# A change to a kernel

A Trainium2 kernel in Tile for eight cores. Each change is traced through the code before it is run; then its result is given, and at the end why.

## The reference

~~~python
import numpy as np
import jax
import jax.numpy as jnp
def _softmax(x, axis=-1):
    return jax.nn.softmax(x, axis=axis)
def _gelu(x):
    return jax.nn.gelu(x, approximate=True)
def _silu(x):
    return jax.nn.silu(x)
def _sigmoid(x):
    return jax.nn.sigmoid(x)
def _layernorm(x, axis=-1, eps=1e-05):
    m = jnp.mean(x, axis=axis, keepdims=True)
    v = jnp.var(x, axis=axis, keepdims=True)
    return (x - m) / jnp.sqrt(v + eps)
def _scatter_add(tgt, idx, src, axis=0):
    return tgt.at[idx].add(src)
def _segment_sum(src, seg, n):
    return jax.ops.segment_sum(src, seg, n)
kernel_name = 'mk_adj_preln_d2_adj_r2_608ef7'
def setup_float32(seed: int=0):
    np.random.seed(seed)
    _w = jnp.asarray
    def _rec_inputs():
        import jax
        import jax.numpy as jnp
        _gk = jax.random.key(0)
        x = -0.0002928 + 1 * jax.random.normal(jax.random.fold_in(_gk, 1), (4096, 256), jnp.float32)
        _a = jax.random.bernoulli(jax.random.fold_in(_gk, 2), 0.000976562, (4096, 4096))
        _a = jnp.logical_or(_a, jnp.swapaxes(_a, -1, -2))
        _a = jnp.logical_or(_a, jnp.eye(4096, dtype=bool))
        _af = _a.astype(jnp.float32)
        adj = _af
        return (x, adj)
    x, adj = _rec_inputs()
    def _L0_gnn_setup():
        import jax, jax.numpy as jnp
        import numpy as np
        N = 4096
        D = 256
        L = 2
        NEG_SLOPE = 0.01
        def _gat_layer(x, W, adj):
            proj = x @ W
            Wh, Ws = jnp.split(proj, 2, axis=-1)
            scores = Wh @ Ws.T
            a = jax.nn.softmax(scores, axis=-1) * adj
            out = a @ Wh
            out = out + x
            return jax.nn.leaky_relu(out, NEG_SLOPE)
        key = jax.random.key(0)
        k1, k2, k3 = jax.random.split(key, 3)
        inputs = jax.random.normal(k1, (N, D), dtype=jnp.float32)
        adj = jax.random.randint(k2, (N, N), 0, 2).astype(jnp.float32)
        W_stack = jax.random.normal(k3, (L, D, 2 * D), dtype=jnp.float32) * (1.0 / np.sqrt(D))
        return {'inputs': inputs, 'adj': adj, 'W_stack': W_stack}
    _L0_gnn_all = _L0_gnn_setup()
    _L0_gnn_in = {k: v for k, v in _L0_gnn_all.items() if k in ('W_stack',)}
    del _L0_gnn_all
    def _L1_gnn_setup():
        import jax, jax.numpy as jnp
        import numpy as np
        N = 4096
        IN_C = 256
        OUT_C = 256
        key = jax.random.key(0)
        k1, k2, k3 = jax.random.split(key, 3)
        adj_matrix = jax.random.uniform(k1, (N, N), dtype=jnp.float32)
        x = jax.random.uniform(k2, (N, IN_C), dtype=jnp.float32)
        weight = jax.random.uniform(k3, (IN_C, OUT_C), dtype=jnp.float32) / 4 - 0.125
        return {'x': x, 'adj_matrix': adj_matrix, 'weight': weight}
    _L1_gnn_all = _L1_gnn_setup()
    _L1_gnn_in = {k: v for k, v in _L1_gnn_all.items() if k in ('weight',)}
    del _L1_gnn_all
    return {'x': x, 'adj': adj, 'L0_gnn_W_stack': _L0_gnn_in['W_stack'], 'L1_gnn_weight': _L1_gnn_in['weight']}
def reference_float32(x, adj, L0_gnn_W_stack, L1_gnn_weight):
    import jax
    import jax.numpy as jnp
    def _L0_gnn_ref(inputs, adj, W_stack):
        import jax, jax.numpy as jnp
        import numpy as np
        N = 4096
        D = 256
        L = 2
        NEG_SLOPE = 0.01
        def _gat_layer(x, W, adj):
            proj = x @ W
            Wh, Ws = jnp.split(proj, 2, axis=-1)
            scores = Wh @ Ws.T
            a = jax.nn.softmax(scores, axis=-1) * adj
            out = a @ Wh
            out = out + x
            return jax.nn.leaky_relu(out, NEG_SLOPE)
        x = inputs
        for l in range(W_stack.shape[0]):
            x = _gat_layer(x, W_stack[l], adj)
        return x
    def _L1_gnn_ref(x, adj_matrix, weight):
        import jax, jax.numpy as jnp
        import numpy as np
        N = 4096
        IN_C = 256
        OUT_C = 256
        n = adj_matrix.shape[0]
        deg = jnp.sum(adj_matrix, axis=1)
        dinv = (deg + 1.0) ** (-0.5)
        aug = dinv[:, None] * (adj_matrix + jnp.eye(n, dtype=adj_matrix.dtype)) * dinv[None, :]
        return jax.nn.relu(aug @ x @ weight)
    h = jnp.maximum(_layernorm(x, axis=-1), 0.0)
    x = x + _L0_gnn_ref(h, adj, L0_gnn_W_stack)
    h = jnp.maximum(_layernorm(x, axis=-1), 0.0)
    x = x + _L1_gnn_ref(h, adj, L1_gnn_weight)
    return x
_drawn_inputs = setup_float32
def setup_float32(seed=0):
    import zlib
    import numpy as np
    out = dict(_drawn_inputs(seed))
    spreads = {}
    factors = {'L0_gnn_W_stack': 3.848}
    for name, (base, spread) in spreads.items():
        noise = np.random.default_rng([zlib.crc32(name.encode()), seed]).standard_normal(out[name].shape)
        drawn = base * np.exp(spread * noise) if base else spread * noise
        out[name] = jnp.asarray(drawn.astype(out[name].dtype))
    for name, factor in factors.items():
        out[name] = (out[name] * factor).astype(out[name].dtype)
    return out
def setup_inputs():
    return {k: jnp.asarray(v).astype(jnp.bfloat16) for k, v in setup_float32(0).items()}
def reference(**inputs):
    out = reference_float32(**{k: v.astype(jnp.float32) for k, v in inputs.items()})
    return jax.tree.map(lambda v: v.astype(jnp.bfloat16), out)
~~~

## The kernel

This version passes the check below.

~~~python
from contextlib import ExitStack
import concourse.bass as bass
import concourse.tile as tile
from concourse import mybir
BF = mybir.dt.bfloat16
HF = mybir.dt.float16
F32 = mybir.dt.float32
AF = mybir.ActivationFunctionType
ALU = mybir.AluOpType
AX = mybir.AxisListType
ET = mybir.EngineType
N, D, R, T = 4096, 256, 8, 4
P = 128
EPS = 1e-5
SLOPE = 0.01
def input_shard_spec():
    rows = (("core_a", "core_b", "hbm"), None)
    return {"x": rows, "adj": rows}
def kernel(tc, ins, outs):
    nc = tc.nc
    out = outs[0]
    with ExitStack() as es_:
        pool = lambda name, bufs: es_.enter_context(tc.sbuf_pool(name=name, bufs=bufs))
        pspool = lambda name, bufs: es_.enter_context(tc.psum_pool(name=name, bufs=bufs))
        const, keep, work, ework = pool("const", 1), pool("keep", 1), pool("work", 2), pool("ework", 3)
        adjp, small = pool("adjp", 3), pool("small", 3)
        ps_s, ps_t, ps_o, ps_m = pspool("ps_s", 4), pspool("ps_t", 2), pspool("ps_o", 1), pspool("ps_m", 1)
        kv = [[keep.tile([P, R, 512], HF, name=f"kv{l}_{c}") for c in range(T)] for l in range(2)]
        gg = [keep.tile([P, R, D], HF, name=f"gg{c}") for c in range(T)]
        og = [keep.tile([P, R, D], BF, name=f"og{c}") for c in range(T)]
        cc = es_.enter_context(tc.collective(
            replica_groups=[list(range(R))], shared_outs=[a[:] for a in (*kv[0], *kv[1], *gg, *og)], sems=16,
        ))
        es_.enter_context(tc.manual_schedule(engines={ET.PE, ET.DVE, ET.Activation, ET.Pool, ET.SP}))
        nc.scalar.preload_act_table_set("natural_log_exp_and_others")
        x0 = keep.tile([P, T, D], BF, name="x0")
        nc.sync.dma_start(out=x0[:], in_=ins["x"].rearrange("(t p) d -> p t d", p=P))
        wst = [const.tile([P, 2, 512], BF, name=f"wst{l}") for l in range(2)]
        wv = ins["L0_gnn_W_stack"].rearrange("l (k p) e -> l p k e", p=P)
        nc.sync.dma_start(out=wst[0][:], in_=wv[0])
        adj = [None] * T
        def load_adj(t):
            adj[t] = adjp.tile([P, N], BF, name="adj")
            nc.sync.dma_start(out=adj[t][:], in_=ins["adj"][t * P:(t + 1) * P, :])
        load_adj(0)
        zw = const.tile([P, 512], BF, name="zw")
        nc.vector.memset(zw[:], 0.0)
        ident = const.tile([P, P], BF, name="ident")
        nc.gpsimd.memset(ident[:], 0.0)
        nc.gpsimd.affine_select(
            out=ident[:], in_=ident[:], compare_op=ALU.not_equal, fill=1.0, base=0,
            pattern=[[-1, P]], channel_multiplier=1,
        )
        identh = const.tile([P, P], HF, name="identh")
        nc.vector.tensor_copy(identh[:], ident[:])
        eps_t = const.tile([P, 1], F32, name="eps_t")
        nc.vector.memset(eps_t[:], EPS)
        warm = ps_m.tile([P, 512], F32, name="misc")
        for _ in range(12):
            nc.tensor.matmul(warm[:], zw[:, 0:P], zw[:], start=True, stop=True)
        at = [[keep.tile([P, R, P], BF, name=f"at{t}_{c}") for c in range(T)] for t in range(T)]
        resid = [[keep.tile([P, D], HF, name=f"res{l}_{t}") for t in range(T)] for l in range(2)]
        xr = [keep.tile([P, D], F32, name=f"xr{t}") for t in range(T)]
        qt = [[keep.tile([P, 2, P], HF, name=f"qt{l}_{t}") for t in range(T)] for l in range(2)]
        gown = [keep.tile([P, D], HF, name=f"gown{t}") for t in range(T)]
        dinv = keep.tile([P, T], F32, name="dinv")
        ldinv = keep.tile([P, T], F32, name="ldinv")
        deg = keep.tile([P, T], F32, name="deg")
        def ln_scale(srcs, extra=None):
            n = len(srcs)
            mv = small.tile([P, n, 2], F32, name=f"ln_mv{n}")
            for i, src in enumerate(srcs):
                st = small.tile([P, 6], F32, name="ln_st")
                nc.vector.bn_stats(out=st[:], in_=src)
                nc.vector.bn_aggr(out=mv[:, i, :], in_=st[:])
            lv = small.tile([P, n], F32, name=f"ln_lv{n}")
            nc.scalar.activation(out=lv[:], in_=mv[:, :, 1], func=AF.Ln, bias=eps_t[:])
            sc = small.tile([P, n], F32, name=f"ln_sc{n}")
            nc.scalar.activation(out=sc[:], in_=lv[:], func=AF.Exp, scale=-0.5)
            if extra is not None:
                sc2 = small.tile([P, n], F32, name="ln_sc2")
                nc.vector.tensor_tensor(out=sc2[:], in0=sc[:], in1=extra, op=ALU.mult)
                sc = sc2
            nb = small.tile([P, n], F32, name=f"ln_nb{n}")
            nc.vector.scalar_tensor_tensor(out=nb[:], in0=mv[:, :, 0], scalar=-1.0, in1=sc[:], op0=ALU.mult, op1=ALU.mult)
            return sc, nb
        def bcast(dst, src, sem):
            inc = cc.remote_dma_broadcast_einops(dst[:], src[:], remote_sem=cc.sems[sem], repeat="R p f -> S p R f")
            cc.wait_inc(cc.sems[sem], inc, acquire=[dst[:]])
        def proj_a(l, t):
            tp = ps_m.tile([P, 2, P], HF, name="misc")
            for k in range(2):
                nc.tensor.transpose(tp[:, k, :], resid[l][t][:, k * P:(k + 1) * P], identh[:])
            hT = work.tile([P, 2, P], HF, name="hT")
            nc.vector.tensor_copy(hT[:], tp[:])
            return hT
        def proj_b(l, t, hT):
            pj = ps_m.tile([P, 512], F32, name="misc")
            for k in range(2):
                nc.tensor.matmul(pj[:, 0:D], hT[:, k, :], wst[l][:, k, 0:D], start=k == 0, stop=k == 1)
            for m in range(2):
                for k in range(2):
                    nc.tensor.matmul(
                        pj[:, D + m * P:D + (m + 1) * P], wst[l][:, k, D + m * P:D + (m + 1) * P], hT[:, k, :],
                        start=k == 0, stop=k == 1,
                    )
            snd = work.tile([P, 512], HF, name="snd")
            nc.scalar.activation(out=snd[:], in_=pj[:], func=AF.Copy)
            bcast(kv[l][t], snd, l * T + t)
            return snd
        def proj_c(l, t, snd):
            tq = ps_m.tile([P, 2, P], HF, name="misc")
            for k in range(2):
                nc.tensor.transpose(tq[:, k, :], snd[:, k * P:(k + 1) * P], identh[:])
            nc.vector.tensor_copy(qt[l][t][:], tq[:])
        def adj_tr(t, c):
            tp = ps_t.tile([P, R, P], BF, name="tp")
            for r in range(R):
                o = r * 512 + c * P
                nc.tensor.transpose(tp[:, r, :], adj[t][:, o:o + P], ident[:])
            nc.scalar.activation(out=at[t][c][:], in_=tp[:], func=AF.Copy)
        def ln0(ts):
            sc, nb = ln_scale([x0[:, t, :] for t in ts])
            for i, t in enumerate(ts):
                nc.scalar.activation(
                    out=resid[0][t][:], in_=x0[:, t, :], func=AF.Relu, scale=sc[:, i:i + 1], bias=nb[:, i:i + 1]
                )
        ln0([0])
        hT = proj_a(0, 0)
        ln0([1, 2, 3])
        snd = proj_b(0, 0, hT)
        for t in range(1, T):
            hT = proj_a(0, t)
            proj_c(0, t - 1, snd)
            snd = proj_b(0, t, hT)
        proj_c(0, T - 1, snd)
        load_adj(1)
        nc.sync.dma_start(out=wst[1][:], in_=wv[1])
        wg = const.tile([P, 2, D], BF, name="wg")
        nc.sync.dma_start(out=wg[:], in_=ins["L1_gnn_weight"].rearrange("(k p) e -> p k e", p=P))
        load_adj(2)
        def degree_ops(t):
            da = work.tile([P, 512], F32, name="da")
            yield lambda: nc.gpsimd.tensor_tensor(out=da[:], in0=adj[t][:, 0:512], in1=adj[t][:, 512:1024], op=ALU.add)
            for b in range(2, 8):
                yield lambda b=b: nc.gpsimd.tensor_tensor(
                    out=da[:], in0=da[:], in1=adj[t][:, b * 512:(b + 1) * 512], op=ALU.add
                )
            for w in (256, 128):
                yield lambda w=w: nc.gpsimd.tensor_tensor(out=da[:, 0:w], in0=da[:, 0:w], in1=da[:, w:2 * w], op=ALU.add)
            yield lambda: nc.vector.reduce_sum(deg[:, t:t + 1], da[:, 0:P], axis=AX.X)
        st = {}
        def s_stage(l, t, c):
            s = [ps_s.tile([P, 512], F32, name="s") for _ in range(2)]
            if (l, t) not in st:
                st[l, t] = dict(nm=small.tile([P, T], F32, name="nm"), ls=small.tile([P, 2 * T], F32, name="ls"), obs=[], n=0)
            d = st[l, t]
            i = d["n"]
            d["n"] += 1
            nm = d["nm"]
            hm = small.tile([P, 2], F32, name="hm")
            for h in range(2):
                for k in range(2):
                    nc.tensor.matmul(
                        s[h][:], qt[l][t][:, k, :],
                        kv[l][c][:, h * 4:(h + 1) * 4, D + k * P:D + (k + 1) * P], start=k == 0, stop=k == 1,
                    )
                nc.vector.reduce_max(hm[:, h:h + 1], s[h][:], axis=AX.X, negate=True)
            nc.vector.tensor_tensor(out=nm[:, i:i + 1], in0=hm[:, 0:1], in1=hm[:, 1:2], op=ALU.min)
            e = [ework.tile([P, 512], HF, name=f"e{h}") for h in range(2)]
            for h in range(2):
                nc.scalar.activation(
                    out=e[h][:], in_=s[h][:], func=AF.Exp, bias=nm[:, i:i + 1], accum_out=d["ls"][:, h * T + i:h * T + i + 1]
                )
            return e
        def t_stage(l, t, c, e):
            tp = ps_t.tile([P, R, P], HF, name="tp")
            for r in range(R):
                nc.tensor.transpose(tp[:, r, :], e[r // 4][:, (r % 4) * P:(r % 4 + 1) * P], identh[:])
            pt = ework.tile([P, R, P], HF, name="pt")
            nc.vector.tensor_tensor(out=pt[:], in0=tp[:], in1=at[t][c][:], op=ALU.mult)
            return pt
        def o_stage(l, t, c, pt):
            o = ps_o.tile([P, D], F32, name="o")
            for r in range(R):
                nc.tensor.matmul(o[:], pt[:, r, :], kv[l][c][:, r, 0:D], start=r == 0, stop=r == R - 1)
            obs = st[l, t]["obs"]
            if len(obs) < T - 1:
                ob = work.tile([P, D], F32, name=f"ob{len(obs)}")
                nc.scalar.activation(out=ob[:], in_=o[:], func=AF.Copy)
                obs.append(ob)
                return None
            return o
        def weights_a(l, t):
            d = st[l, t]
            d["nmin"] = small.tile([P, 1], F32, name="nmin")
            nc.vector.tensor_reduce(out=d["nmin"][:], in_=d["nm"][:], axis=AX.X, op=ALU.min)
            d["w"] = small.tile([P, 2, T], F32, name="w")
            for h in range(2):
                nc.scalar.activation(out=d["w"][:, h, :], in_=d["nm"][:], func=AF.Exp, scale=-1.0, bias=d["nmin"][:])
        def weights_b(l, t):
            d = st[l, t]
            junk = small.tile([P, 2 * T], F32, name="junk")
            lt = small.tile([P, 1], F32, name="lt")
            nc.vector.scalar_tensor_tensor(
                out=junk[:], in0=d["w"][:].rearrange("p h c -> p (h c)"), scalar=1.0, in1=d["ls"][:],
                op0=ALU.mult, op1=ALU.mult, accum_out=lt[:],
            )
            rl = small.tile([P, 1], F32, name="rl")
            nc.vector.reciprocal(rl[:], lt[:])
            wl = small.tile([P, T], F32, name="wl")
            nc.vector.tensor_scalar(out=wl[:], in0=d["w"][:, 0, :], scalar1=rl[:], scalar2=None, op0=ALU.mult)
            d["wl"] = wl
            d["acc"] = resid[l][t]
        def partial(l, t, i):
            d = st[l, t]
            na = work.tile([P, D], F32, name="f32w")
            nc.vector.scalar_tensor_tensor(
                out=na[:], in0=d["obs"][i][:], scalar=d["wl"][:, i:i + 1], in1=d["acc"][:], op0=ALU.mult, op1=ALU.add
            )
            d["acc"] = na
        def finish(l, t, o):
            d = st[l, t]
            pre = work.tile([P, D], F32, name="f32p")
            nc.vector.scalar_tensor_tensor(
                out=pre[:], in0=o[:], scalar=d["wl"][:, T - 1:T], in1=d["acc"][:], op0=ALU.mult, op1=ALU.add
            )
            if l == 0:
                nc.vector.scalar_tensor_tensor(out=resid[1][t][:], in0=pre[:], scalar=SLOPE, in1=pre[:], op0=ALU.mult, op1=ALU.max)
                return
            xo = work.tile([P, D], F32, name="f32p")
            nc.vector.scalar_tensor_tensor(out=xo[:], in0=pre[:], scalar=SLOPE, in1=pre[:], op0=ALU.mult, op1=ALU.max)
            nc.vector.tensor_tensor(out=xr[t][:], in0=xo[:], in1=x0[:, t, :], op=ALU.add)
            bst = small.tile([P, 6], F32, name="ln_st")
            nc.vector.bn_stats(out=bst[:], in_=xr[t][:])
            mv = small.tile([P, 2], F32, name="g_mv")
            nc.vector.bn_aggr(out=mv[:], in_=bst[:])
            lv = small.tile([P, 1], F32, name="g_lv")
            nc.scalar.activation(out=lv[:], in_=mv[:, 1:2], func=AF.Ln, bias=eps_t[:])
            sc = small.tile([P, 1], F32, name="g_sc")
            nc.scalar.activation(out=sc[:], in_=lv[:], func=AF.Exp, scale=-0.5, bias=ldinv[:, t:t + 1])
            d["g"] = (mv, sc)
        def finish_g(t):
            mv, sc = st[1, t]["g"]
            nb = small.tile([P, 1], F32, name="g_nb")
            nc.vector.scalar_tensor_tensor(out=nb[:], in0=mv[:, 0:1], scalar=-1.0, in1=sc[:], op0=ALU.mult, op1=ALU.mult)
            nc.scalar.activation(out=gown[t][:], in_=xr[t][:], func=AF.Relu, scale=sc[:], bias=nb[:])
            bcast(gg[t], gown[t], 8 + t)
        items = [(0, t, c) for t in range(T) for c in range(T)]
        items += [(1, *a) for a in ((0, 0), (0, 1), (0, 2), (1, 0), (1, 1), (0, 3), (1, 2), (1, 3))]
        items += [(1, t, c) for t in (2, 3) for c in range(T)]
        last_of = {(l, t): max(n for n, i in enumerate(items) if i[:2] == (l, t)) for l in range(2) for t in range(T)}
        zt = [None, None]
        def z_own(pr):
            z = zt[pr] = ps_s.tile([P, 2, 2, P], F32, name="s")
            for q in range(2):
                for m in range(2):
                    nc.tensor.matmul(
                        z[:, q, m, :], gown[pr * 2 + q][:, m * P:(m + 1) * P],
                        identh[:], start=q == 0 and m == 0, stop=False, skip_group_check=True,
                    )
        def z_part(t, c):
            z = zt[t // 2]
            for r in range(R):
                for m in range(2):
                    nc.tensor.matmul(
                        z[:, t % 2, m, :], gg[c][:, r, m * P:(m + 1) * P], at[t][c][:, r, :],
                        start=False, stop=False, skip_group_check=True,
                    )
        def z_fin(t):
            zb = work.tile([P, 2, P], HF, name="zb")
            nc.vector.tensor_copy(zb[:], zt[t // 2][:, t % 2])
            po = ps_m.tile([P, D], F32, name="misc")
            for k in range(2):
                nc.tensor.matmul(po[:], zb[:, k, :], wg[:, k, :], start=k == 0, stop=k == 1)
            rl = work.tile([P, D], F32, name="f32w")
            nc.scalar.activation(out=rl[:], in_=po[:], func=AF.Relu, scale=dinv[:, t:t + 1])
            fo = work.tile([P, D], BF, name="fo")
            nc.vector.tensor_tensor(out=fo[:], in0=rl[:], in1=xr[t][:], op=ALU.add)
            bcast(og[t], fo, 12 + t)
            nc.sync.dma_start(out=out.rearrange("(r t p) d -> t p r d", r=R, t=T)[t], in_=og[t][:])
        dq = [op for t in range(T) for op in degree_ops(t)]
        NI = len(items)
        es, pts = {}, {}
        pend_a, pend_b, pend_c, pend_g = [], [], [], []
        adj_tr(0, 0)
        adj_tr(0, 1)
        es[0] = s_stage(*items[0])
        for n in range(NI + 1):
            lt_prev = items[n - 1][:2] if n >= 1 and last_of[items[n - 1][:2]] == n - 1 else None
            lt_cur = items[n][:2] if n < NI and last_of[items[n][:2]] == n else None
            if n == 6:
                load_adj(3)
            if lt_cur:
                weights_a(*lt_cur)
            if n + 1 < NI:
                es[n + 1] = s_stage(*items[n + 1])
            if pend_a:
                l_, t_ = pend_a.pop(0)
                pend_b.append((l_, t_, proj_a(l_, t_)))
            elif pend_c:
                proj_c(*pend_c.pop(0))
            if pend_g:
                finish_g(pend_g.pop(0))
            if lt_cur:
                weights_b(*lt_cur)
            if n >= 1:
                if lt_prev:
                    partial(*lt_prev, 2)
                o = o_stage(*items[n - 1], pts.pop(n - 1))
                if o is not None:
                    finish(*lt_prev, o)
                    (pend_a if lt_prev[0] == 0 else pend_g).append((1, lt_prev[1]) if lt_prev[0] == 0 else lt_prev[1])
            if n < NI:
                pts[n] = t_stage(*items[n], es.pop(n))
            if lt_cur:
                partial(*lt_cur, 0)
                partial(*lt_cur, 1)
            if pend_b:
                l_, t_, hT_ = pend_b.pop(0)
                pend_c.append((l_, t_, proj_b(l_, t_, hT_)))
            if n + 2 < 16:
                adj_tr(*items[n + 2][1:])
            for _ in range(3):
                if dq and n >= 1:
                    dq.pop(0)()
            if n == 18:
                d1 = small.tile([P, T], F32, name="d1")
                nc.scalar.activation(out=d1[:], in_=deg[:], func=AF.Ln, bias=1.0)
                nc.scalar.activation(out=dinv[:], in_=d1[:], func=AF.Exp, scale=-0.5)
                nc.vector.tensor_scalar(out=ldinv[:], in0=d1[:], scalar1=-0.5, scalar2=None, op0=ALU.mult)
        finish_g(pend_g.pop(0))
        z_own(0)
        for t in range(2):
            for c in range(3):
                z_part(t, c)
        z_part(0, 3)
        z_own(1)
        z_part(1, 3)
        z_fin(0)
        z_part(2, 0)
        z_fin(1)
        for c in range(1, 4):
            z_part(2, c)
        z_part(3, 0)
        z_fin(2)
        for c in range(1, 4):
            z_part(3, c)
        z_fin(3)
~~~

## The check

Each version is built for the chip and then run in the instruction-level simulator with its race detector on. The run must end, and the outputs must be finite and agree with the reference within bounds. A version can fail by a data race, a semaphore race, a deadlock, NaN or inf, wrong values, a read of memory that it has not written, or a refusal by the build. The simulator fills memory that was never written with NaN and refuses most reads of bytes that still belong to an earlier tile. Tile gives a tile its slot at its first write; tiles of one tag take their slots in the order in which the code first writes them, while other ready work may be reordered; a deadlock over slots is found when the kernel is built. The race detector takes semaphore waits and drains, with what follows from them, as order. Queue order serves between TensorE's matmuls and transposes, except in the row-tile case below; on another engine it does not order a compute instruction's write after an earlier compute instruction's read, whatever the distance. It also counts as data races, when nothing orders them, two engines on one PSUM bank and 32-partition quadrant, reads included; two matmuls from different row tiles of one tiling mode into one bank and quadrant; and two Pool instructions in which different Q7 cores both read or both write the same 16 partitions, the cores being counted from each operand's start partition. A wait on an engine's compute instruction covers its earlier compute instructions. Most reads of SBUF or PSUM bytes last written under another tensor's name are refused, padding included.

## Change 1, to the kernel above

~~~diff
--- before.py
+++ after.py
@@ -23,8 +23,8 @@
         pool = lambda name, bufs: es_.enter_context(tc.sbuf_pool(name=name, bufs=bufs))
         pspool = lambda name, bufs: es_.enter_context(tc.psum_pool(name=name, bufs=bufs))
         const, keep, work, ework = pool("const", 1), pool("keep", 1), pool("work", 2), pool("ework", 3)
-        adjp, small = pool("adjp", 3), pool("small", 3)
-        ps_s, ps_t, ps_o, ps_m = pspool("ps_s", 4), pspool("ps_t", 2), pspool("ps_o", 1), pspool("ps_m", 1)
+        adjp, small, snd_p = pool("adjp", 3), pool("small", 3), pool("snd_p", 3)
+        ps_s, ps_t, ps_o = pspool("ps_s", 2), pspool("ps_t", 2), pspool("ps_o", 2)
         kv = [[keep.tile([P, R, 512], HF, name=f"kv{l}_{c}") for c in range(T)] for l in range(2)]
         gg = [keep.tile([P, R, D], HF, name=f"gg{c}") for c in range(T)]
         og = [keep.tile([P, R, D], BF, name=f"og{c}") for c in range(T)]
@@ -41,7 +41,7 @@
         adj = [None] * T
         def load_adj(t):
             adj[t] = adjp.tile([P, N], BF, name="adj")
-            nc.sync.dma_start(out=adj[t][:], in_=ins["adj"][t * P:(t + 1) * P, :])
+            (nc.sync if t == 0 else nc.gpsimd).dma_start(out=adj[t][:], in_=ins["adj"][t * P:(t + 1) * P, :])
         load_adj(0)
         zw = const.tile([P, 512], BF, name="zw")
         nc.vector.memset(zw[:], 0.0)
@@ -55,8 +55,8 @@
         nc.vector.tensor_copy(identh[:], ident[:])
         eps_t = const.tile([P, 1], F32, name="eps_t")
         nc.vector.memset(eps_t[:], EPS)
-        warm = ps_m.tile([P, 512], F32, name="misc")
-        for _ in range(12):
+        warm = ps_o.tile([P, 512], F32, name="o")
+        for _ in range(9):
             nc.tensor.matmul(warm[:], zw[:, 0:P], zw[:], start=True, stop=True)
         at = [[keep.tile([P, R, P], BF, name=f"at{t}_{c}") for c in range(T)] for t in range(T)]
         resid = [[keep.tile([P, D], HF, name=f"res{l}_{t}") for t in range(T)] for l in range(2)]
@@ -66,36 +66,18 @@
         dinv = keep.tile([P, T], F32, name="dinv")
         ldinv = keep.tile([P, T], F32, name="ldinv")
         deg = keep.tile([P, T], F32, name="deg")
-        def ln_scale(srcs, extra=None):
-            n = len(srcs)
-            mv = small.tile([P, n, 2], F32, name=f"ln_mv{n}")
-            for i, src in enumerate(srcs):
-                st = small.tile([P, 6], F32, name="ln_st")
-                nc.vector.bn_stats(out=st[:], in_=src)
-                nc.vector.bn_aggr(out=mv[:, i, :], in_=st[:])
-            lv = small.tile([P, n], F32, name=f"ln_lv{n}")
-            nc.scalar.activation(out=lv[:], in_=mv[:, :, 1], func=AF.Ln, bias=eps_t[:])
-            sc = small.tile([P, n], F32, name=f"ln_sc{n}")
-            nc.scalar.activation(out=sc[:], in_=lv[:], func=AF.Exp, scale=-0.5)
-            if extra is not None:
-                sc2 = small.tile([P, n], F32, name="ln_sc2")
-                nc.vector.tensor_tensor(out=sc2[:], in0=sc[:], in1=extra, op=ALU.mult)
-                sc = sc2
-            nb = small.tile([P, n], F32, name=f"ln_nb{n}")
-            nc.vector.scalar_tensor_tensor(out=nb[:], in0=mv[:, :, 0], scalar=-1.0, in1=sc[:], op0=ALU.mult, op1=ALU.mult)
-            return sc, nb
         def bcast(dst, src, sem):
             inc = cc.remote_dma_broadcast_einops(dst[:], src[:], remote_sem=cc.sems[sem], repeat="R p f -> S p R f")
             cc.wait_inc(cc.sems[sem], inc, acquire=[dst[:]])
         def proj_a(l, t):
-            tp = ps_m.tile([P, 2, P], HF, name="misc")
+            tp = ps_o.tile([P, 2, P], HF, name="o")
             for k in range(2):
                 nc.tensor.transpose(tp[:, k, :], resid[l][t][:, k * P:(k + 1) * P], identh[:])
             hT = work.tile([P, 2, P], HF, name="hT")
-            nc.vector.tensor_copy(hT[:], tp[:])
+            nc.scalar.activation(out=hT[:], in_=tp[:], func=AF.Copy)
             return hT
         def proj_b(l, t, hT):
-            pj = ps_m.tile([P, 512], F32, name="misc")
+            pj = ps_o.tile([P, 512], F32, name="o")
             for k in range(2):
                 nc.tensor.matmul(pj[:, 0:D], hT[:, k, :], wst[l][:, k, 0:D], start=k == 0, stop=k == 1)
             for m in range(2):
@@ -104,56 +86,62 @@
                         pj[:, D + m * P:D + (m + 1) * P], wst[l][:, k, D + m * P:D + (m + 1) * P], hT[:, k, :],
                         start=k == 0, stop=k == 1,
                     )
-            snd = work.tile([P, 512], HF, name="snd")
+            snd = snd_p.tile([P, 512], HF, name="snd")
             nc.scalar.activation(out=snd[:], in_=pj[:], func=AF.Copy)
             bcast(kv[l][t], snd, l * T + t)
             return snd
         def proj_c(l, t, snd):
-            tq = ps_m.tile([P, 2, P], HF, name="misc")
+            tq = ps_o.tile([P, 2, P], HF, name="o")
             for k in range(2):
                 nc.tensor.transpose(tq[:, k, :], snd[:, k * P:(k + 1) * P], identh[:])
-            nc.vector.tensor_copy(qt[l][t][:], tq[:])
+            nc.scalar.activation(out=qt[l][t][:], in_=tq[:], func=AF.Copy)
         def adj_tr(t, c):
             tp = ps_t.tile([P, R, P], BF, name="tp")
             for r in range(R):
                 o = r * 512 + c * P
                 nc.tensor.transpose(tp[:, r, :], adj[t][:, o:o + P], ident[:])
             nc.scalar.activation(out=at[t][c][:], in_=tp[:], func=AF.Copy)
-        def ln0(ts):
-            sc, nb = ln_scale([x0[:, t, :] for t in ts])
-            for i, t in enumerate(ts):
-                nc.scalar.activation(
-                    out=resid[0][t][:], in_=x0[:, t, :], func=AF.Relu, scale=sc[:, i:i + 1], bias=nb[:, i:i + 1]
-                )
-        ln0([0])
+        mv = small.tile([P, T, 2], F32, name="mv0")
+        lv = small.tile([P, T], F32, name="lv0")
+        sc = small.tile([P, T], F32, name="sc0")
+        for t in range(T):
+            bst = small.tile([P, 6], F32, name="ln_st")
+            nc.vector.bn_stats(out=bst[:], in_=x0[:, t, :])
+            nc.vector.bn_aggr(out=mv[:, t, :], in_=bst[:])
+        cent = [work.tile([P, D], F32, name="f32p" if t % 2 else "f32w") for t in range(T)]
+        for a, b in ((0, 1), (1, T)):
+            nc.scalar.activation(out=lv[:, a:b], in_=mv[:, a:b, 1], func=AF.Ln, bias=eps_t[:])
+            nc.scalar.activation(out=sc[:, a:b], in_=lv[:, a:b], func=AF.Exp, scale=-0.5)
+        for t in range(T):
+            nc.vector.tensor_scalar(
+                out=cent[t][:], in0=x0[:, t, :], scalar1=mv[:, t, 0:1], scalar2=0.0, op0=ALU.subtract, op1=ALU.max
+            )
+            nc.vector.tensor_scalar(out=resid[0][t][:], in0=cent[t][:], scalar1=sc[:, t:t + 1], scalar2=None, op0=ALU.mult)
+        snds = []
         hT = proj_a(0, 0)
-        ln0([1, 2, 3])
-        snd = proj_b(0, 0, hT)
-        for t in range(1, T):
-            hT = proj_a(0, t)
-            proj_c(0, t - 1, snd)
-            snd = proj_b(0, t, hT)
-        proj_c(0, T - 1, snd)
+        for t in range(T):
+            nxt = proj_a(0, t + 1) if t + 1 < T else None
+            snds.append(proj_b(0, t, hT))
+            hT = nxt
+        for t in range(T):
+            proj_c(0, t, snds[t])
+            adj_tr(0, t)
+        nc.gpsimd.dma_start(out=wst[1][:], in_=wv[1])
         load_adj(1)
-        nc.sync.dma_start(out=wst[1][:], in_=wv[1])
         wg = const.tile([P, 2, D], BF, name="wg")
-        nc.sync.dma_start(out=wg[:], in_=ins["L1_gnn_weight"].rearrange("(k p) e -> p k e", p=P))
+        nc.gpsimd.dma_start(out=wg[:], in_=ins["L1_gnn_weight"].rearrange("(k p) e -> p k e", p=P))
         load_adj(2)
         def degree_ops(t):
-            da = work.tile([P, 512], F32, name="da")
-            yield lambda: nc.gpsimd.tensor_tensor(out=da[:], in0=adj[t][:, 0:512], in1=adj[t][:, 512:1024], op=ALU.add)
-            for b in range(2, 8):
-                yield lambda b=b: nc.gpsimd.tensor_tensor(
-                    out=da[:], in0=da[:], in1=adj[t][:, b * 512:(b + 1) * 512], op=ALU.add
-                )
-            for w in (256, 128):
-                yield lambda w=w: nc.gpsimd.tensor_tensor(out=da[:, 0:w], in0=da[:, 0:w], in1=da[:, w:2 * w], op=ALU.add)
-            yield lambda: nc.vector.reduce_sum(deg[:, t:t + 1], da[:, 0:P], axis=AX.X)
+            da = work.tile([P, D], F32, name="da")
+            yield lambda: nc.gpsimd.tensor_tensor(out=da[:], in0=adj[t][:, 0:D], in1=adj[t][:, D:2 * D], op=ALU.add)
+            for b in range(2, N // D):
+                yield lambda b=b: nc.gpsimd.tensor_tensor(out=da[:], in0=da[:], in1=adj[t][:, b * D:(b + 1) * D], op=ALU.add)
+            yield lambda: nc.vector.reduce_sum(deg[:, t:t + 1], da[:], axis=AX.X)
         st = {}
         def s_stage(l, t, c):
-            s = [ps_s.tile([P, 512], F32, name="s") for _ in range(2)]
+            s = ps_s.tile([P, 1024], F32, name="s")
             if (l, t) not in st:
-                st[l, t] = dict(nm=small.tile([P, T], F32, name="nm"), ls=small.tile([P, 2 * T], F32, name="ls"), obs=[], n=0)
+                st[l, t] = dict(nm=small.tile([P, T], F32, name="nm"), ls=small.tile([P, T], F32, name="ls"), obs=[], n=0, np=0)
             d = st[l, t]
             i = d["n"]
             d["n"] += 1
@@ -162,21 +150,18 @@
             for h in range(2):
                 for k in range(2):
                     nc.tensor.matmul(
-                        s[h][:], qt[l][t][:, k, :],
+                        s[:, h * 512:(h + 1) * 512], qt[l][t][:, k, :],
                         kv[l][c][:, h * 4:(h + 1) * 4, D + k * P:D + (k + 1) * P], start=k == 0, stop=k == 1,
                     )
-                nc.vector.reduce_max(hm[:, h:h + 1], s[h][:], axis=AX.X, negate=True)
+                nc.vector.reduce_max(hm[:, h:h + 1], s[:, h * 512:(h + 1) * 512], axis=AX.X, negate=True)
             nc.vector.tensor_tensor(out=nm[:, i:i + 1], in0=hm[:, 0:1], in1=hm[:, 1:2], op=ALU.min)
-            e = [ework.tile([P, 512], HF, name=f"e{h}") for h in range(2)]
-            for h in range(2):
-                nc.scalar.activation(
-                    out=e[h][:], in_=s[h][:], func=AF.Exp, bias=nm[:, i:i + 1], accum_out=d["ls"][:, h * T + i:h * T + i + 1]
-                )
+            e = ework.tile([P, 1024], HF, name="e")
+            nc.scalar.activation(out=e[:], in_=s[:], func=AF.Exp, bias=nm[:, i:i + 1], accum_out=d["ls"][:, i:i + 1])
             return e
         def t_stage(l, t, c, e):
             tp = ps_t.tile([P, R, P], HF, name="tp")
             for r in range(R):
-                nc.tensor.transpose(tp[:, r, :], e[r // 4][:, (r % 4) * P:(r % 4 + 1) * P], identh[:])
+                nc.tensor.transpose(tp[:, r, :], e[:, r * P:(r + 1) * P], identh[:])
             pt = ework.tile([P, R, P], HF, name="pt")
             nc.vector.tensor_tensor(out=pt[:], in0=tp[:], in1=at[t][c][:], op=ALU.mult)
             return pt
@@ -195,30 +180,31 @@
             d = st[l, t]
             d["nmin"] = small.tile([P, 1], F32, name="nmin")
             nc.vector.tensor_reduce(out=d["nmin"][:], in_=d["nm"][:], axis=AX.X, op=ALU.min)
-            d["w"] = small.tile([P, 2, T], F32, name="w")
-            for h in range(2):
-                nc.scalar.activation(out=d["w"][:, h, :], in_=d["nm"][:], func=AF.Exp, scale=-1.0, bias=d["nmin"][:])
+            d["w"] = small.tile([P, T], F32, name="w")
+            nc.scalar.activation(out=d["w"][:], in_=d["nm"][:], func=AF.Exp, scale=-1.0, bias=d["nmin"][:])
         def weights_b(l, t):
             d = st[l, t]
-            junk = small.tile([P, 2 * T], F32, name="junk")
+            junk = small.tile([P, T], F32, name="junk")
             lt = small.tile([P, 1], F32, name="lt")
             nc.vector.scalar_tensor_tensor(
-                out=junk[:], in0=d["w"][:].rearrange("p h c -> p (h c)"), scalar=1.0, in1=d["ls"][:],
+                out=junk[:], in0=d["w"][:], scalar=1.0, in1=d["ls"][:],
                 op0=ALU.mult, op1=ALU.mult, accum_out=lt[:],
             )
             rl = small.tile([P, 1], F32, name="rl")
             nc.vector.reciprocal(rl[:], lt[:])
             wl = small.tile([P, T], F32, name="wl")
-            nc.vector.tensor_scalar(out=wl[:], in0=d["w"][:, 0, :], scalar1=rl[:], scalar2=None, op0=ALU.mult)
+            nc.vector.tensor_scalar(out=wl[:], in0=d["w"][:], scalar1=rl[:], scalar2=None, op0=ALU.mult)
             d["wl"] = wl
             d["acc"] = resid[l][t]
-        def partial(l, t, i):
-            d = st[l, t]
-            na = work.tile([P, D], F32, name="f32w")
-            nc.vector.scalar_tensor_tensor(
-                out=na[:], in0=d["obs"][i][:], scalar=d["wl"][:, i:i + 1], in1=d["acc"][:], op0=ALU.mult, op1=ALU.add
-            )
-            d["acc"] = na
+        def partial(l, t):
+            d = st[l, t]
+            for i in range(d["np"], len(d["obs"])):
+                ob = d["obs"][i]
+                d["np"] += 1
+                na = work.tile([P, D], F32, name="f32w")
+                nc.gpsimd.tensor_scalar(out=ob[:], in0=ob[:], scalar1=d["wl"][:, i:i + 1], scalar2=0.0, op0=ALU.mult, op1=ALU.add)
+                nc.gpsimd.tensor_tensor(out=na[:], in0=ob[:], in1=d["acc"][:], op=ALU.add)
+                d["acc"] = na
         def finish(l, t, o):
             d = st[l, t]
             pre = work.tile([P, D], F32, name="f32p")
@@ -270,7 +256,7 @@
         def z_fin(t):
             zb = work.tile([P, 2, P], HF, name="zb")
             nc.vector.tensor_copy(zb[:], zt[t // 2][:, t % 2])
-            po = ps_m.tile([P, D], F32, name="misc")
+            po = ps_o.tile([P, D], F32, name="o")
             for k in range(2):
                 nc.tensor.matmul(po[:], zb[:, k, :], wg[:, k, :], start=k == 0, stop=k == 1)
             rl = work.tile([P, D], F32, name="f32w")
@@ -283,11 +269,10 @@
         NI = len(items)
         es, pts = {}, {}
         pend_a, pend_b, pend_c, pend_g = [], [], [], []
-        adj_tr(0, 0)
-        adj_tr(0, 1)
         es[0] = s_stage(*items[0])
-        for n in range(NI + 1):
-            lt_prev = items[n - 1][:2] if n >= 1 and last_of[items[n - 1][:2]] == n - 1 else None
+        for n in range(NI + 2):
+            prev = n - 2
+            lt_prev = items[prev][:2] if prev >= 0 and last_of[items[prev][:2]] == prev else None
             lt_cur = items[n][:2] if n < NI and last_of[items[n][:2]] == n else None
             if n == 6:
                 load_adj(3)
@@ -304,24 +289,26 @@
                 finish_g(pend_g.pop(0))
             if lt_cur:
                 weights_b(*lt_cur)
-            if n >= 1:
-                if lt_prev:
-                    partial(*lt_prev, 2)
-                o = o_stage(*items[n - 1], pts.pop(n - 1))
+            if prev >= 0:
+                o = o_stage(*items[prev], pts.pop(prev))
+                if lt_cur:
+                    partial(*lt_cur)
+                if items[n - 1:n] and last_of[items[n - 1][:2]] == n - 1:
+                    partial(*items[n - 1][:2])
                 if o is not None:
                     finish(*lt_prev, o)
-                    (pend_a if lt_prev[0] == 0 else pend_g).append((1, lt_prev[1]) if lt_prev[0] == 0 else lt_prev[1])
+                    if lt_prev[0] == 0:
+                        pend_a.append((1, lt_prev[1]))
+                    else:
+                        pend_g.append(lt_prev[1])
             if n < NI:
                 pts[n] = t_stage(*items[n], es.pop(n))
-            if lt_cur:
-                partial(*lt_cur, 0)
-                partial(*lt_cur, 1)
             if pend_b:
                 l_, t_, hT_ = pend_b.pop(0)
                 pend_c.append((l_, t_, proj_b(l_, t_, hT_)))
-            if n + 2 < 16:
+            if 4 <= n + 2 < 16:
                 adj_tr(*items[n + 2][1:])
-            for _ in range(3):
+            for _ in range(5):
                 if dq and n >= 1:
                     dq.pop(0)()
             if n == 18:
~~~

### Trace

1. The hunks, in order.
   - Pools: `snd_p` is new with 3 buffers. `ps_s` goes to 2, `ps_o` to 2, and `ps_m` is removed.
   - `load_adj(t>0)` moves to the gpsimd queue.
   - `warm`, `proj_a`, `proj_b`, `proj_c` and `po` take tag "o". The `hT` and `qt` copies move to ScalarE.
   - The first layernorm becomes subtract/max then multiply, through `cent` (tags "f32w"/"f32p").
   - Startup keeps four `snds`, and `adj_tr(0, t)` moves there.
   - `da` shrinks to 256 columns, so each t has 16 degree operations.
   - `s` becomes [P,1024], with one `e`, one exp, and `ls`, `w` and `junk` of width T.
   - `partial` moves to Pool and covers all available `obs`.
   - The main loop delays `o_stage` by two items, runs to NI+2, and pops five degree operations per trip.

2. PSUM space. `s` is 1024*4 = 4096 B, two banks, times 2 = 4 banks. `tp` is 8*128*2 = 2048 B, times 2 = 2 banks. "o" is at most 2048 B, times 2 = 2 banks. The total is exactly 8. The z tile (2048 B) fits in an "s" slot. Each score matmul writes 512 fp32, one bank. The exp reads two banks in one instruction, which the Trainium skill's page "Advanced Engine Details and Errata" permits.

3. SBUF space, per partition.
   - keep: x0 2048, kv 65536, gg 16384, og 16384, at 32768, resid 4096, xr 4096, qt 4096, gown 2048, three padded small tiles 96. Sum 147552.
   - const: 4096+1024+256+256+32+1024 = 6688.
   - adjp: 24576.
   - work: (512+1024+1024+1024+3072+512+512)*2 = 15360.
   - ework: (2048+2048)*3 = 12288.
   - snd_p: 3072.
   - small: 18 tags*32*3 = 1728.
   - The sum is 211264. The Trainium skill's SBUF page gives about 208 KiB, that is 212992, so it fits. It is also below the earlier version's total, whose `da` and `snd` in `work` were larger.

4. Does keeping four `snds` in three slots deadlock? `snd3` needs `snd0` released, and `proj_c(0, 0, snds[0])`, a later line, reads `snd0`. ScalarE order: hT0, hT1, snd0, hT2, snd1, hT3, snd2, snd3, qt0. PE order ends pj2, pj3, tq0. The "o" slots run warm A, tp0 B, tp1 A, pj0 B, tp2 A, pj1 B, tp3 A, pj2 B, pj3 A, tq0 B. So pj3 needs only hT3, and tq0 needs only the snd2 copy. Both precede snd3 on ScalarE. PE can therefore run the tq0 transposes while ScalarE is held at snd3. They and broadcast 0 release `snd0`, and snd3 goes on. tq1 takes slot A after the snd3 copy. There is no cycle. First-write order within each tag is kept; only work on another engine runs ahead.

5. Layernorm. All four `bn_aggr` writes come before the `Ln` reads of `mv[:, a:b, 1]`, and `sc` is written for 0:1 and 1:4. max(x-mean,0)*sc equals relu((x-mean)*sc), because sc is positive. `cent` uses two slots each of f32w and f32p for two tiles each. `eps_t` is written earlier.

6. Loop indices. At n=0, `items[-1:0]` is empty, and at n=33 `items[32:33]` is empty, so `last_of` is never indexed wrongly. `prev` runs 0 to 31, and `pts.pop(31)` occurs at n=33. `pt` has at most three live tiles in three slots. `adj_tr` covers (0,0..3) at startup and items 4..15 for n=2..13, so every `at` is written before `t_stage(n)`.

7. Are kv and qt of layer 1 written early enough in the code with the longer delay? (0,3) ends at item 15 and finishes at n=17. At n=18 `proj_a` and `proj_b` run, and at n=19 `proj_c`. Item 21 (1,0,3) issues its scores at n=20, after that broadcast. `kv[1][2]` comes at n=14 and is needed at n=17. `qt[1][0]` comes at n=7. All hold.

8. Degree. 64 operations at five per trip from n=1 end at n=13, before the `Ln` at n=18. `load_adj(3)` at n=6 reuses adj0's slot. The first 16 operations have been issued by n=4, and `adj_tr(0,*)` earlier. Sixteen blocks of 256 columns sum to the full 4096. The gpsimd loads are plain, with no transpose, so SWDGE has nothing forbidden to do.

9. `partial`. For (0,0): at n=3, prev=1, so two obs are folded. At n=4 the third is folded, and at n=5 `finish` runs. The item order of each (l,t) matches column i of `nm`, `ls`, `w` and `wl`. `wl` is written by `weights_b` before the first `partial`. Pool's operands are all SBUF: ob and wl fp32, acc fp16 or fp32. Every operand starts at partition 0 with the same core split, so core k reads only what core k wrote of `ob`.

10. The interleaved part is harder. At n=21 (last of (1,0), prev=19), obs for t=0 already number 3, so three f32w tiles are made and the last stays live. At n=22, prev=20 gives t=1 its second ob. At n=23 `partial((1,1))` comes before `finish((1,0), o)`, with only two f32w slots. Its first `na` takes the slot freed by t0's second tile. Its second `na` needs t0's third tile released, and that tile's reader is the later `finish`. Does Pool then block DVE? `finish` on DVE reads `o` from PE, `wl`, and t0's third tile, which Pool wrote at n=21. Nothing before it on DVE reads t1's `na`. DVE proceeds, the slot is freed, and Pool goes on. This is again a cross-engine wait without a cycle. At n=24 t1's third ob is folded, and at n=25 `finish` runs.

11. Pool also issues gpsimd loads and new arithmetic alongside broadcasts. Where `bcast` waits is hidden inside `cc`. If Pool holds the wait, each core's send precedes its own wait, and every operand of the send comes from earlier work. `snd0` release depends on broadcast 0 and on PE, not on the later gpsimd loads.

12. Softmax values. `nm` is minus the maximum over both halves, exp accumulates 1024 columns into one `ls`, and `w` = exp(max_i - max). The product sum over T columns equals the old sum over 2T with duplicated weights. The `e` slices at `r * P` match the kv order by core.

13. PSUM sharing. `zt` takes each "s" slot after the exp releases it. `start=True` appears only on the first matmul of the pair, so the other three column ranges have clear bits and are overwritten; with separate banks, no other group clears them. In `z_fin(2)` DVE reads a bank that PE also writes for t=3. Tile serialises same-bank accesses of two engines within one tensor. `o` is read by `finish` while the next "o" tile is in another bank.

14. Gather at the end. Layer-1 finishes fall at n=23, 25, 29, 33, and `finish_g` at 24, 26, 30 and after the loop, so `pend_g` holds exactly one entry there. `ldinv` (n=18) precedes n=23.

15. Forecast: a pass. The riskiest places are the two slot waits whose release is a later line: `snd3`, closed by `tq[:, k, :], snd[:, k * P:(k + 1) * P]` on PE, which needs only earlier ScalarE copies, and t1's second `na`, closed by `finish(*lt_prev, o)` on DVE. A residual chance of a deadlock rests on those two.

Verdict before the run: it passes the check (chance of passing: 82 in 100).

### Result

The version passed the check.

## Why change 1 passed

A near version gave wrong values:

~~~text
AssertionError: relative error 2.443468e-02 > 2e-2
assert 0.02443468343626441 < 0.02
~~~

From that version to this one:

~~~diff
--- before.py
+++ after.py
@@ -142,5 +142,5 @@
             s = ps_s.tile([P, 1024], F32, name="s")
             if (l, t) not in st:
-                st[l, t] = dict(nm=small.tile([P, T], F32, name="nm"), ls=small.tile([P, T], F32, name="ls"), obs=[], n=0)
+                st[l, t] = dict(nm=small.tile([P, T], F32, name="nm"), ls=small.tile([P, T], F32, name="ls"), obs=[], n=0, np=0)
             d = st[l, t]
             i = d["n"]
@@ -199,5 +199,7 @@
         def partial(l, t):
             d = st[l, t]
-            for i, ob in enumerate(d["obs"]):
+            for i in range(d["np"], len(d["obs"])):
+                ob = d["obs"][i]
+                d["np"] += 1
                 na = work.tile([P, D], F32, name="f32w")
                 nc.gpsimd.tensor_scalar(out=ob[:], in0=ob[:], scalar1=d["wl"][:, i:i + 1], scalar2=0.0, op0=ALU.mult, op1=ALU.add)
@@ -292,4 +294,6 @@
                 if lt_cur:
                     partial(*lt_cur)
+                if items[n - 1:n] and last_of[items[n - 1][:2]] == n - 1:
+                    partial(*items[n - 1][:2])
                 if o is not None:
                     finish(*lt_prev, o)
~~~

The easiest place to break is the third partial. With `prev = n - 2`, `partial(*lt_cur)` runs at a tile's last item, after `o_stage` of the item two back. For seven of the eight (l, t) pairs `obs` then holds two entries. For (0,0) this is n=3, with prev=1. The third entry comes at n=4, and `finish` at n=5 adds only the fourth chunk. For (1,0), whose items are 16, 17, 18 and 21, all three entries exist at n=21.

The lines `if items[n - 1:n] and last_of[items[n - 1][:2]] == n - 1:` and `partial(*items[n - 1][:2])` fold the late entry one trip later, before `finish`. `range(d["np"], len(d["obs"]))` makes the second call start there. Without it the first two entries, already scaled in place by `wl`, would be scaled and added again; that variant was not run.

The near version has neither the second call nor `np`, so the third chunk's term is left out of seven outputs. Its message, `relative error 2.443468e-02 > 2e-2`, fits that finite loss, and its diff touches nothing else. The rule comes from the code: every entry of `obs` must enter `acc` exactly once before `finish`.

On a chip. No chip run of this version is shown, and a pass in the simulator leaves that open.

The trace in hindsight. Step 9 decided it: two entries are folded at n=3, the third at n=4, and `finish` follows at n=5. Step 10 recounts the exception (1,0) correctly. One reason in step 3 is off: `snd` was not larger before, since its two buffers in `work` took 2048 B and the three in `snd_p` take 3072 B; the total fell through `da` and the fewer `small` tags. Step 15 ranked the two slot waits as riskiest; the near run instead shows the late fold to be the delicate place. The build and run settle the doubts about `snd3` and about the second `na` of (1,1). Step 11 rested on unseen code (`If Pool holds the wait`): by default `cc.wait_inc` executes nothing and holds no engine, and this core's later accesses to the `acquire` buffers wait.

To carry over. When a software pipeline gains a stage of delay, count for each tile, irregular orders included, how many partial results exist at every fold, and check that each is added exactly once before the final step.
